# A change to a kernel

A Trainium2 kernel in raw Bass. Each change is traced through the code before it is run; then its result is given, and at the end why.

## The inputs

From the reference program:

~~~python
kernel_name = 'mk_early_fusion_embed_d2_tok_img768_r4_f64e65'
~~~

The reference program's inputs, by name, type and shape:

~~~text
x: float32 [8, 2, 128, 128]
x_txt: int32 [8, 128]
mask_BS_i2_0: int32 [8, 128]
L0_tok_proj_w: float32 [192, 512]
L0_tok_proj_b: float32 [192]
L0_tok_pos_emb: float32 [1, 64, 192]
L0_txt_token_table: float32 [8000, 192]
L0_txt_segm_table: float32 [3, 192]
L0_attn_W_biv: float32 [192, 192]
L0_attn_b_biv: float32 [192]
L0_attn_W_decay: float32 [1, 192]
L0_attn_b_decay: float32 [1]
L0_attn_W_in: float32 [192, 192]
L0_attn_b_in: float32 [192]
L0_ffn_router_w: float32 [192, 8]
L0_ffn_router_b: float32 [8]
L0_ffn_w1: float32 [8, 192, 288]
L0_ffn_b1: float32 [8, 288]
L0_ffn_w2: float32 [8, 288, 192]
L0_ffn_b2: float32 [8, 192]
L1_attn_qkv_w: float32 [576, 192]
L1_attn_proj_w: float32 [192, 192]
L1_attn_proj_b: float32 [192]
L1_ffn_ln_gamma: float32 [192]
L1_ffn_ln_beta: float32 [192]
L1_ffn_router_w: float32 [192, 8]
L1_ffn_w1: float32 [8, 192, 768]
L1_ffn_w2: float32 [8, 768, 192]
~~~

## The kernel

This version passes the check below. Parts that the changes do not touch are left out, as marked.

~~~python
from contextlib import ExitStack
import numpy as np
import concourse.bass as bass
from concourse import mybir
F32 = mybir.dt.float32
I32 = mybir.dt.int32
U32 = mybir.dt.uint32
ALU = mybir.AluOpType
ACT = mybir.ActivationFunctionType
AX = mybir.AxisListType.X
P = 128
B, NPATCH, NTXT, D = 8, 64, 128, 192
T = NPATCH + NTXT
NTOK = B * T
NJ = NTOK // P
NPJ = B * NPATCH // P
KC = 96
NK = D // KC
# ... lines 19 to 22 left out
NE = 8
TOPK = 2
NA = TOPK * NJ
NT = NTOK * TOPK // P + NE - 1
HID0, HID1 = 288, 768
HC0, HC1 = 96, 128
NH, HD = 12, 16
ROWS = NTOK + P
EPS = 1e-5
TCH = 64
NCHUNK = T // TCH
RING = 4
TWO_PI = 2.0 * np.pi
C1 = 6.28125
# ... lines 37 to 44 stand in the diff
C_EPS, C_HPI, C_PART = C_PAD + 1, C_PAD + 2, C_PAD + 3
NCONST = C_PART + 1
def build(nc, x, out):
    ctx = ExitStack()
    with ctx:
        def sb(name, shape, dt=F32):
            return ctx.enter_context(nc.sbuf_tensor(name, shape, dt))
        def sem(name):
            return ctx.enter_context(nc.semaphore(name))
        class Chain:
            def __init__(self, eng, s):
                self.eng, self.sem, self.n = eng, s, 0
            def __call__(self, ins):
                self.n += 1
                ins.then_inc(self.sem, 1)
                self.eng.wait_ge(self.sem, self.n)
# ... lines 61 to 63 left out
        con = sb("con", [P, NCONST])
        ident = con[:, C_ID:C_ID + P]
# ... lines 66 to 69 left out
        xn = sb("xn", [P, NJ, D])
        a1 = sb("a1", [P, NJ, D])
        xT = sb("xT", [KC + 1, NK, NTOK])
        st = sb("st", [P, NJ, 6])
        mv = sb("mv", [P, NJ, 2])
        std = sb("std", [P, NJ])
        rstd = sb("rstd", [P, NJ])
        nmr = sb("nmr", [P, NJ])
        ids = sb("ids", [P, B], I32)
        ids2 = sb("ids2", [P, B], I32)
# ... lines 80 to 86 stand in the diff
        lgs = sb("lgs", [P, NJ, NE])
        mx = sb("mx", [P, NJ, 8])
        ix = sb("ix", [P, NJ, 8], U32)
        ex = sb("ex", [P, NJ, NE + 2])
        idxf = sb("idxf", [P, NJ, 2])
        oh = sb("oh", [P, 2, NJ, NE])
        msk = sb("msk", [P, NJ, NE])
        gate = sb("gate", [P, 2, NJ])
        sm = sb("sm", [P, 3, NJ])
        rt = sb("rt", [P, 4, NE * NJ])
        te = sb("te", [P, 4, NE])
# ... lines 98 to 105 left out
        xTs = sb("xTs", [KC + 1, 2, NK, P])
# ... lines 107 to 109 left out
        def carve(reg, n):
            nonlocal o
            o += n
            return reg[:, o - n:o]
# ... lines 114 to 130 left out
        patchT = carve(reg1, 4 * PD).rearrange("p (k t) -> p k t", k=4)
        projT = carve(reg1, 4 * D).rearrange("p (k n) -> p k n", k=4)
        lab = carve(reg1, B * NTXT)[0:NSEG, :].bitcast(I32)
        lab2 = carve(reg1, B * NTXT)[0:NSEG, :].bitcast(I32)
        lab3 = carve(reg1, B * NTXT)[0:NSEG, :].bitcast(I32)
        ohl = carve(reg1, B * NTXT)[0:NSEG, :]
        zero = a1[:, 0, :]
        NR2 = NE * NK * HID0 + NE * (HID0 // HC0) * D
        reg2 = sb("reg2", [P, NR2])
        o = 0
        w1a = carve(reg2, NE * NK * HID0)[0:KC + 1, :].rearrange("p (e k f) -> p e k f", e=NE, k=NK)
        w2a = carve(reg2, NE * (HID0 // HC0) * D)[0:KC + 1, :].rearrange("p (e c n) -> p e c n", e=NE, n=D)
# ... lines 143 to 157 stand in the diff
        xs = carve(reg3, RING * D).rearrange("p (s n) -> p s n", s=RING)
        ys = carve(reg3, RING * D).rearrange("p (s n) -> p s n", s=RING)
        bank = [ctx.enter_context(nc.psum_tensor(f"bank{i}", [P, 512], F32)) for i in range(8)]
        ld_con = sem("ld_con"); ld_lab = sem("ld_lab"); ld_ids = sem("ld_ids"); ld_seg = sem("ld_seg")
        ld_patch = sem("ld_patch"); ld_pos = sem("ld_pos"); ld_wst = sem("ld_wst")
        ld_ffn0 = sem("ld_ffn0"); ld_attn = sem("ld_attn"); ld_ffn1 = sem("ld_ffn1"); ld_rt = sem("ld_rt")
        zero_ready = sem("zero_ready"); zero_done = sem("zero_done"); bzero_done = sem("bzero_done")
        ids_ready = sem("ids_ready"); ohl_ready = sem("ohl_ready")
        gath = [sem(f"gath{q}") for q in range(4)]
        patch_mm = sem("patch_mm"); seg_mm = sem("seg_mm")
# ... lines 168 to 175 stand in the diff
        rk_ready = sem("rk_ready"); y_ready = sem("y_ready"); trig_ready = sem("trig_ready")
        m_ready = sem("m_ready")
        scanned = sem("scanned"); back_mm = sem("back_mm")
        xd_written = sem("xd_written")
        lg_mm = sem("lg_mm"); ex_in = sem("ex_in"); ex_out = sem("ex_out"); msk_ready = sem("msk_ready")
        rank_mm = sem("rank_mm"); one_ready = sem("one_ready"); inv_mm = sem("inv_mm")
        route_done = sem("route_done")
        gidx_ready = sem("gidx_ready"); sidx_ready = sem("sidx_ready")
        xs_ready = [sem(f"xs_ready{s}") for s in range(RING)]
        scat = [sem(f"scat{s}") for s in range(RING)]
# ... lines 186 to 197 stand in the diff
                     for b in range(B)]
            pairs.append((dv[:, NPATCH:T, :].rearrange("b t n -> t b n"), buf[:, NPJ:NJ, :]))
            return pairs
        def prep_angle(eng, ns, link, c):
            tt, ts = ns.tensor_tensor, ns.tensor_scalar
            eng.wait_ge(sq_ready, c + 1)
            link(tt(th[:, 0], sq[:, 0], sq[:, 1], ALU.add))
            tt(th[:, 0], th[:, 0], sq[:, 2], ALU.add).then_inc(th2_ready, 1)
            eng.wait_ge(th_ready, c + 1)
            link(ts(yy[:, 0], th[:, 1], float(1.0 / TWO_PI), MAGIC, ALU.mult, ALU.add))
            ts(nn[:, 0], yy[:, 0], MAGIC, -C1, ALU.subtract, ALU.mult)
            link(ts(nn[:, 1], yy[:, 0], MAGIC, -C2, ALU.subtract, ALU.mult))
# ... lines 210 to 239 left out
        def trig_of(act, link, c):
# ... lines 241 to 244 left out
            nc.scalar.activation(th[:, 1], th[:, 0], ACT.Sqrt).then_inc(th_ready, 1)
# ... lines 246 to 248 left out
            nc.scalar.activation(trig[:, 2], trig[:, 1], ACT.Sin, bias=con[:, C_HPI:C_HPI + 1],
                                 scale=-1.0).then_inc(trig_ready, 1)
        def recip_of(dve, V, link, c):
            dve.wait_ge(th_ready, c + 1)
            link(V.tensor_scalar(rk[:, 0], th[:, 1], 1e-8, None, ALU.max))
            V.reciprocal(rk[:, 0], rk[:, 0]).then_inc(rk_ready, 1)
        @block.sync
        def _(sp):
            sp.dma_start(con[:, :], x["consts"]).then_inc(ld_con, 16)
            sp.dma_start(patchT, x["patchT"].rearrange("(k p) t -> p k t", p=P)).then_inc(ld_patch, 16)
            sp.dma_start(projT, x["projT"].rearrange("(k p) n -> p k n", p=P)).then_inc(ld_patch, 16)
            for k in range(NK):
                sp.dma_start(wst[0:KC, k, :, :], x["wst"][k * KC:(k + 1) * KC, :, :]).then_inc(ld_wst, 16)
            sp.dma_start(wst[KC:KC + 1, 1, :, :], x["wst_b"]).then_inc(ld_wst, 16)
            sp.wait_ge(xn_ready, NJ)
            sp.wait_ge(zero_ready, 1)
            for l in range(2):
                for p in range(2):
                    sp.dma_start(acc[l][p].rearrange("(a p) n -> p a n", p=P),
                                 zero.unsqueeze(1).to_broadcast([P, ROWS // P, D])).then_inc(zero_done, 16)
            sp.dma_start(xd[NTOK:ROWS, :], zero).then_inc(zero_done, 16)
            for e in range(NE):
                sp.dma_start(w1a[0:KC, e, :, :], x["w1a"][e].rearrange("(k p) f -> p k f", p=KC)).then_inc(ld_ffn0, 16)
                sp.dma_start(w2a[0:KC, e, :, :], x["w2a"][e].rearrange("(c p) n -> p c n", p=KC)).then_inc(ld_ffn0, 16)
            sp.dma_start(w1a[KC:KC + 1, :, 1, :], x["b1a"].rearrange("(a e) f -> a e f", a=1)).then_inc(ld_ffn0, 16)
            sp.dma_start(w2a[KC:KC + 1, :, 2, :], x["b2a"].rearrange("(a e) n -> a e n", a=1)).then_inc(ld_ffn0, 16)
            def write_rows(n):
                for dst, src in tok_rows(xd, xn, sp, None):
                    sp.dma_start(dst, src).then_inc(xd_written, 16)
            def load_acc(l):
                for s in range(RING):
                    sp.wait_ge(scat[s], 16 * (sum(1 for i in range(NT) if i % RING == s) * (l + 1)))
                for p, buf in enumerate((xn, a1)):
                    for dr, sbuf in tok_rows(acc[l][p], buf, sp, None):
                        sp.dma_start(sbuf, dr).then_inc(acc_ld[p], 16)
            sp.wait_ge(xn_ready, 2 * NJ)
            write_rows(0)
            sp.wait_ge(h_ready, 2)
            for e in range(NE):
                sp.wait_ge(g2_mm, 3 * e + 1)
# ... lines 289 to 295 stand in the diff
            for dr, sbuf in tok_rows(out, h, sp, None):
                sp.dma_start(dr, sbuf).then_inc(stored, 16)
            sp.wait_ge(stored, 16 * 9)
        @block.gpsimd
        def _(pool):
# ... lines 301 to 303 left out
            for b in range(B):
                pool.indirect_dma_start(xn[:, NPJ + b, :], None, x["table"],
# ... lines 306 to 310 left out
            def expert_dma(l):
# ... lines 312 to 323 left out
                def scatter(iv, s):
# ... lines 325 to 332 left out
                    pool.indirect_dma_start(acc[l][s % 2],
                                            bass.IndirectOffsetOnAxis(ap=sidx[:, s:s + 1], axis=0),
                                            ys[:, s, :], None, compute_op=ALU.add).then_inc(scat[s], 16)
# ... lines 336 to 356 left out
        def _(act):
# ... lines 358 to 360 left out
            act.dma_start(segt[:, :], x["segm"]).then_inc(ld_seg, 16)
            act.dma_start(sinpos[:, :], x["sinpos"]).then_inc(ld_pos, 16)
            act.dma_start(bp[0:NPATCH, 0, :], x["pos"]).then_inc(ld_pos, 16)
            act.dma_start(bp[NPATCH:P, 0, :], x["pos"]).then_inc(ld_pos, 16)
            act.dma_start(bp[:, 1, :], x["projb"].partition_broadcast(P)).then_inc(ld_pos, 16)
# ... lines 366 to 390 stand in the diff
                    act.wait_ge(proj_mm, u + 1)
                    ps = bank[2 + u % 6]
                    if g == 0:
                        halves = [(0, 0, 0, NPATCH), (1, 256, 0, NPATCH)]
                    else:
                        halves = [(g - 1, 0, NPATCH, T)]
                    for k, (hf, col, t0, t1) in enumerate(halves):
                        n = NCH * (t1 - t0)
                        pr = slice(64 * hf, 64 * hf + 64)
                        if cc == 0:
                            ins = nc.scalar.activation(
                                dec[pr, :, t0:t1], ps[pr, col:col + n].rearrange("p (a t) -> p a t", a=NCH),
# ... lines 403 to 413 left out
            def experts(l, func, hid):
                def copy_g(iv, s, first=False):
                    if not first:
                        act.wait_ge(xs_ready[s], 16 * (per[s] * l + iv))
                    nc.scalar.activation(gidx[:, s:s + 1], idxs[:, bass.ds(iv * RING + s, 1)],
                                         ACT.Copy).then_inc(gidx_ready, 1)
                def copy_s(iv, s, first=False):
                    if not first:
                        act.wait_ge(scat[s], 16 * (per[s] * l + iv))
                    nc.scalar.activation(sidx[:, s:s + 1], idxs[:, bass.ds(iv * RING + s, 1)],
                                         ACT.Copy).then_inc(sidx_ready, 1)
# ... lines 425 to 450 left out
                last = NT // RING - 1
                with act.Fori(1, last) as iv:
                    for s in range(RING):
                        step(iv, s)
                for s in range(RING):
# ... lines 456 to 468 stand in the diff
        @block.vector
        def _(dve):
            link = Chain(dve, dve_self)
            V = nc.vector
            V.memset(xT[KC:KC + 1, 1, :], 1.0)
            V.memset(xTs[KC:KC + 1, :, 1, :], 1.0).then_inc(ones_ready, 1)
            dve.wait_ge(ld_lab, 16)
            dve.wait_ge(ld_con, 16)
            link(V.tensor_scalar(lab2, lab, 0, NSEG, ALU.is_lt, ALU.mult))
            link(V.tensor_tensor(lab3, lab, lab2, ALU.add))
            link(V.tensor_scalar(lab2, lab3, 0, NSEG - 1, ALU.max, ALU.min))
            V.tensor_scalar(ohl, lab2, con[0:NSEG, C_PART:C_PART + 1], None, ALU.is_equal).then_inc(ohl_ready, 1)
# ... lines 481 to 486 left out
            for q in range(2):
                dve.wait_ge(patch_mm, q + 1)
                last = V.tensor_tensor(h[:, 2 * q:2 * q + 2, :],
                                       bank[q][:, 0:2 * D].rearrange("p (a n) -> p a n", a=2),
                                       bp[:, 0:1, :].to_broadcast([P, 2, D]), ALU.add)
            for q in range(4):
                dve.wait_ge(seg_mm, q + 1)
                last = V.tensor_tensor(h[:, NPJ + 2 * q:NPJ + 2 * q + 2, :],
                                       bank[2 + q][:, 0:2 * D].rearrange("p (a n) -> p a n", a=2),
                                       sinpos[:, :].unsqueeze(1).to_broadcast([P, 2, D]), ALU.add)
            link(last)
            for q in range(4):
                dve.wait_ge(gath[q], 32)
# ... lines 500 to 521 stand in the diff
            def xt_evac(n):
                m = XT_PASS[n]
                for q in range(NPAIR):
# ... lines 525 to 538 stand in the diff
            link(V.memset(hist[:, 0, :, 0:3], 0.0))
            for g in range(3):
                for c in range(3):
                    u = 4 * g + c + 1
                    dve.wait_ge(proj_mm, u + 1)
                    ps = bank[2 + u % 6]
                    if g == 0:
                        halves = [(0, 0, 0, NPATCH), (1, 256, 0, NPATCH)]
                    else:
                        halves = [(g - 1, 0, NPATCH, T)]
# ... lines 549 to 558 left out
            def steps(t0, n):
                def one(t, k):
                    if k:
                        dve.wait_ge(scan_self, k)
                    V.tensor_tensor(prod.rearrange("p (a r c) -> p a r c", a=NCH, r=3), Mt[:, t],
                                    hist[:, t].unsqueeze(2).to_broadcast([P, NCH, 3, 4]),
                                    ALU.mult).then_inc(scan_self, 1)
                    dve.wait_ge(scan_self, k + 1)
                    V.tensor_reduce(hist[:, t + 1, :, 0:3],
                                    prod.rearrange("p (a r c) -> p a r c", a=NCH, r=3),
                                    AX, ALU.add).then_inc(scan_self, 1)
# ... lines 570 to 579 left out
            dve.wait_ge(scan_self, 2 * T)
# ... lines 581 to 591 left out
            dve.sem_inc(h_ready, 2)
            def route(l):
# ... lines 594 to 612 left out
                V.tensor_tensor(msk[:, :, :], oh[:, 0], oh[:, 1], ALU.add).then_inc(msk_ready, 1)
# ... lines 614 to 652 left out
                for k in range(2):
                    ks = slice(k * NJ, (k + 1) * NJ)
                    bk = [P, NJ, 32]
# ... lines 656 to 660 left out
                for k in range(4):
                    ks = slice(k * NA // 4, (k + 1) * NA // 4)
                    ba = [P, NA // 4, P]
                    V.tensor_tensor(oneA[:, ks, :], iota.unsqueeze(1).to_broadcast(ba),
                                    slf[:, 2, ks].unsqueeze(2).to_broadcast(ba), ALU.is_equal).then_inc(one_ready, 1)
# ... lines 666 to 679 left out
            def experts(l, hid, hc):
                nhc = hid // hc
                per = [sum(1 for i in range(NT) if i % RING == s) for s in range(RING)]
                def evac_x(i, p):
# ... lines 684 to 686 left out
                    dst = xTs[0:KC, p, :, :]
                    src = bank[p][0:KC, 0:2 * P].rearrange("p (k t) -> p k t", k=NK)
                    if l == 0:
                        V.tensor_copy(dst, src).then_inc(tx_ev, 1)
                    else:
                        V.tensor_scalar(dst[:, 0, :], src[:, 0, :], gb[:, 0, 0:1], gb[:, 1, 0:1], ALU.mult, ALU.add)
                        V.tensor_scalar(dst[:, 1, :], src[:, 1, :], gb[:, 0, 1:2], gb[:, 1, 1:2],
                                        ALU.mult, ALU.add).then_inc(tx_ev, 1)
# ... lines 695 to 703 left out
                def evac_y(iv, s, first=False):
# ... lines 705 to 708 left out
                    V.tensor_scalar(ys[:, s, :], bank[6][:, 0:D], gs[:, bass.ds(i, 1)], None,
                                    ALU.mult).then_inc(y_ev, 1)
# ... lines 711 to 723 left out
                for s in range(RING):
                    step(last, s, xx=last * RING + s + 2 < NT)
                for s in range(NT - (last + 1) * RING):
                    step(last + 1, s, xx=(last + 1) * RING + s + 2 < NT)
            def add_acc(l):
# ... lines 729 to 791 stand in the diff
            dve.sem_inc(fin_ready, 1)
        @block.tensor
        def _(pe):
            MM = nc.tensor.matmul
            def rows(k, biased=True):
                return KC + 1 if (k == NK - 1 and biased) else KC
            pe.wait_ge(ld_con, 16)
            pe.wait_ge(ld_patch, 32)
            for q in range(2):
                for jj in range(2):
                    j = 2 * q + jj
# ... lines 803 to 814 left out
            def transposes(n):
                m = XT_PASS[n]
                for q in range(NPAIR):
                    pe.wait_ge(xn_ready, (n - 1) * NJ + 2 * q + 2)
                    if m * NPAIR + q >= 2:
                        pe.wait_ge(xT_ready, m * NPAIR + q - 1)
                    for k in range(NK):
                        for jj in range(2):
                            ins = nc.tensor.transpose(bank[q % 2][0:KC, (2 * k + jj) * P:(2 * k + jj + 1) * P],
# ... lines 824 to 835 stand in the diff
            def ranks(l):
                pe.wait_ge(msk_ready, l + 1)
                m = msk[:, :, :].rearrange("p j e -> p (j e)")
                MM(bank[7][:, 96:192], con[:, C_TRI:C_TRI + P], m, start=True, stop=True)
                MM(bank[7][:, 192:288], con[:, C_ONE:C_ONE + P], m, start=True, stop=True).then_inc(rank_mm, 1)
                for a in range(NA):
                    if a % (NA // 4) == 0:
                        pe.wait_ge(one_ready, 4 * l + a // (NA // 4) + 1)
                    ins = MM(bank[6][:, 0:64], oneA[:, a, :], oneB[:, a, :, :].rearrange("p v q -> p (v q)"),
                             start=(a == 0), stop=(a == NA - 1))
                ins.then_inc(inv_mm, 1)
            def experts(l, hid, hc, w1, w2, biased):
# ... lines 848 to 875 left out
                def t_h(i):
# ... lines 877 to 879 left out
                    for c in range(nhc):
                        bk, col = (bank[4], c * P) if nhc <= 4 else (bank[4 + c // 3], (c % 3) * P)
# ... lines 882 to 895 left out
                pe.wait_ge(ld_ffn0 if l == 0 else ld_ffn1, 16 * (2 * NE + 2) if l == 0 else 16 * 2 * NE)
# ... lines 897 to 924 left out
            for g in range(3):
                pe.wait_ge(xT_ready, 2 * (g + 1))
# ... lines 927 to 941 left out
            for q in range(2):
                for c in range(3):
                    for a in range(2):
                        ins = MM(bank[q][NPATCH * a:NPATCH * (a + 1), c * P:(c + 1) * P],
                                 hist[:, 1:NPATCH + 1, 2 * q + a, c], ident, start=True, stop=True)
                ins.then_inc(back_mm, 1)
            for ch in range(NCH):
                for c in range(3):
                    ins = nc.tensor.transpose(bank[2 + ch][:, c * P:(c + 1) * P], hist[:, NPATCH + 1:T + 1, ch, c],
                                              ident)
                ins.then_inc(back_mm, 1)
            transposes(2)
# ... lines 954 to 1021 stand in the diff
def constants():
    c = np.zeros((P, NCONST), np.float32)
    p = np.arange(P)
    c[:, C_ID:C_ID + P] = np.eye(P)
    c[:, C_TRI:C_TRI + P] = p[:, None] < p[None, :]
# ... lines 1027 to 1032 stand in the diff
    for j in range(NJ):
        if j < NPJ:
            row = (2 * j + p // NPATCH) * T + p % NPATCH
        else:
            row = (j - NPJ) * T + NPATCH + p
        c[:, C_TOK + j] = row + 1
    c[:, C_PAD] = NTOK + 1 + p
    c[:, C_EPS] = EPS
    c[:, C_HPI] = np.pi / 2
    c[:, C_PART] = p
    pos = np.arange(NTXT, dtype=np.float32)[:, None]
# ... lines 1044 to 1047 left out
def kernel(**inp):
# ... lines 1049 to 1051 left out
    con, sinpos = constants()
# ... lines 1053 to 1091 left out
~~~

## The check

Each version is built for the chip and then run in the instruction-level simulator with its race detector on. The run must end, and the outputs must be finite and agree with the reference within bounds. A version can fail by a data race, a semaphore race, a deadlock, NaN or inf, wrong values, a read of memory that it has not written, or a refusal by the build. The simulator fills memory that was never written with NaN and refuses most reads of bytes that still belong to an earlier tile.

## Change 1, to the kernel above

~~~diff
--- before.py
+++ after.py
@@ -37,8 +37,9 @@
 C2 = TWO_PI - C1
 MAGIC = 1.5 * 2.0 ** 23
 PI_DOWN = 3.1415925
-C_ID, C_TRI, C_ONE, C_MASK, C_IOTA = 0, 128, 256, 384, 480
-C_THR = 608
+C_ID, C_TRI, C_ONE, C_IOTA, C_MASK = 0, P, 2 * P, 3 * P, 4 * P
+KV = KC + KC // HD
+C_THR = C_MASK + KV
 C_RST = C_THR + NJ
 C_TOK = C_RST + NE * NJ
 C_PAD = C_TOK + NJ
@@ -80,7 +81,9 @@
         segt = sb("segt", [NSEG, D])
         wst = sb("wst", [KC + 1, NK, 4, P])
         rw0 = sb("rw0", [KC + 1, NK, NE])
-        rw1 = sb("rw1", [KC, NK, NE])
+        rw1 = sb("rw1", [KC + 1, NK, NE])
+        rwg = sb("rwg", [KC + 1, NK, NE])
+        z = sb("z", [P, 3, NH])
         gb = sb("gb", [KC, 2, NK])
         qkvw = sb("qkvw", [KC, NK, 3 * D])
         prw = sb("prw", [KC + 1, NK, D])
@@ -143,15 +146,14 @@
         o = 0
         qT = carve(reg2, NK * NTOK)[0:KC, :].rearrange("p (g t) -> p g t", g=NK)
         kb = carve(reg2, NJ * D).rearrange("p (j n) -> p j n", j=NJ)
-        vb = carve(reg2, NJ * NK * (KC + 1)).rearrange("p (j g n) -> p j g n", j=NJ, g=NK)
-        kvm = carve(reg2, 2 * NK * KC)[0:KC, :].rearrange("p (i g n) -> p i g n", i=2, g=NK)
-        ksm = carve(reg2, 2 * NK * KC)[0:KC, :].rearrange("p (i g n) -> p i g n", i=2, g=NK)
-        rec = carve(reg2, NK * T)[0:KC, :].rearrange("p (g t) -> p g t", g=NK)
+        vb = carve(reg2, NJ * NK * KV).rearrange("p (j n) -> p j n", n=KV)
+        kvm = carve(reg2, 2 * 4 * KV)[0:KC, :].rearrange("p (i a n) -> p i a n", i=2, a=4)
         assert o <= NR2
         reg3 = sb("reg3", [P, NA * P])
         oneA = reg3[:, :].rearrange("p (a r) -> p a r", a=NA)
         oneB = a1[:, :, :].rearrange("p j n -> p (j n)")[:, 0:NA * 64].rearrange("p (a v q) -> p a v q", a=NA, v=2)
-        attT = reg3[0:KC + 1, 0:NK * NTOK].rearrange("p (g b t) -> p g b t", g=NK, b=B)
+        attT = reg3[0:KC + 1, 0:NK * NTOK].rearrange("p (g t) -> p g t", g=NK)
+        att = a1
         o = 0
         hact = carve(reg3, HID1)
         hTs = carve(reg3, HID1)
@@ -168,8 +170,11 @@
         ones_ready = sem("ones_ready")
         dve_self = sem("dve_self"); act_self = sem("act_self"); pool_self = sem("pool_self"); pool_turn = sem("pool_turn")
         scan_self = sem("scan_self")
-        var_ready = sem("var_ready"); std_ready = sem("std_ready"); rstd_ready = sem("rstd_ready")
-        xn_ready = sem("xn_ready"); xt_psum = sem("xt_psum"); xT_ready = sem("xT_ready")
+        var_ready = [sem("var_ready"), sem("var5_ready")]
+        std_ready = [sem("std_ready"), sem("std5_ready")]
+        rstd_ready = [sem("rstd_ready"), sem("rstd5_ready")]
+        xn_ready = sem("xn_ready"); xn5_ready = sem("xn5_ready")
+        xt_psum = sem("xt_psum"); xT_ready = sem("xT_ready")
         h_ready = sem("h_ready")
         proj_mm = sem("proj_mm"); ev_act = sem("ev_act"); ev_dve = sem("ev_dve")
         sq_ready = sem("sq_ready"); th2_ready = sem("th2_ready"); th_ready = sem("th_ready")
@@ -186,12 +191,25 @@
         tx_mm = sem("tx_mm"); tx_ev = sem("tx_ev"); g1_mm = sem("g1_mm"); act_done = sem("act_done")
         th_mm = sem("th_mm"); th_ev = sem("th_ev"); g2_mm = sem("g2_mm"); y_ev = sem("y_ev")
         acc_ld = [sem(f"acc_ld{g}") for g in range(2)]
-        kv_mm = sem("kv_mm"); kv_ev = sem("kv_ev"); q_mm = sem("q_mm"); q_ev = sem("q_ev")
+        kv_mm = sem("kv_mm"); k_ev = sem("k_ev"); v_ev = sem("v_ev"); q_mm = sem("q_mm"); q_ev = sem("q_ev")
+        bb_ready = sem("bb_ready"); bias_mm = sem("bias_mm"); rwg_ready = sem("rwg_ready")
         st_mm = sem("st_mm"); st_ev = sem("st_ev"); nd_mm = sem("nd_mm"); att_ready = sem("att_ready")
+        at_mm = sem("at_mm"); at_ev = sem("at_ev")
+        res_done = sem("res_done"); xt5_mm = sem("xt5_mm"); xT5_ready = sem("xT5_ready")
         pr_mm = sem("pr_mm"); fin_ready = sem("fin_ready"); stored = sem("stored")
         block = ctx.enter_context(nc.Block())
         NPAIR = NJ // 2
-        XT_PASS = {1: 0, 2: 1, 3: 2, 5: 3}
+        NBP = B // 2
+        XT_PASS = {1: 0, 2: 1, 3: 2}
+        def trio(i):
+            return [i, NPJ + 2 * i, NPJ + 2 * i + 1]
+        GROUPS = {n: [list(range(4 * g, 4 * g + 4)) for g in range(3)] for n in (1, 2, 3)}
+        GROUPS[4] = GROUPS[5] = [trio(i) for i in range(NBP)]
+        def ln_sem(n, g):
+            return (0, 3 * (n - 1) + g + 1) if n < 5 else (1, g + 1)
+        def ln_cols(n, g):
+            m = len(GROUPS[n][0])
+            return slice(m * g, m * g + m)
         def tok_rows(dram, buf, eng, s):
             dv = dram[0:NTOK, :].rearrange("(b t) n -> b t n", b=B)
             pairs = [(dv[b, 0:NPATCH, :], buf[NPATCH * (b % 2):NPATCH * (b % 2) + NPATCH, b // 2, :])
@@ -289,7 +307,7 @@
                 sp.dma_start(w1b[:, e, :, :], x["w1b"][e].rearrange("(k p) f -> p k f", p=KC)).then_inc(ld_ffn1, 16)
                 sp.dma_start(w2b[:, e, :, :], x["w2b"][e].rearrange("(c p) n -> p c n", p=HC1)).then_inc(ld_ffn1, 16)
             load_acc(0)
-            sp.wait_ge(xn_ready, 5 * NJ)
+            sp.wait_ge(xn5_ready, NJ)
             write_rows(1)
             load_acc(1)
             sp.wait_ge(fin_ready, 1)
@@ -366,25 +384,32 @@
             for k in range(NK):
                 rows = slice(k * KC, (k + 1) * KC)
                 act.dma_start(rw0[0:KC, k, :], x["rw0"][rows, :]).then_inc(ld_rt, 16)
-                act.dma_start(rw1[:, k, :], x["rw1"][rows, :]).then_inc(ld_rt, 16)
+                act.dma_start(rw1[0:KC, k, :], x["rw1"][rows, :]).then_inc(ld_rt, 16)
                 act.dma_start(qkvw[:, k, :], x["qkvT"][rows, :]).then_inc(ld_attn, 16)
                 act.dma_start(prw[0:KC, k, :], x["prT"][rows, :]).then_inc(ld_attn, 16)
             act.dma_start(rw0[KC:KC + 1, 1, :], x["rb0"]).then_inc(ld_rt, 16)
             act.dma_start(gb[:, :, :], x["gb"]).then_inc(ld_rt, 16)
             act.dma_start(prw[KC:KC + 1, 1, :], x["prb"]).then_inc(ld_attn, 16)
             act.wait_ge(ld_con, 16)
-            def ln(n, src, dst):
+            def ln_std(n, g):
+                w, m = ln_sem(n, g)
+                js = ln_cols(n, g)
+                act.wait_ge(var_ready[w], m)
+                nc.scalar.activation(std[:, js], mv[:, js, 1], ACT.Sqrt,
+                                     bias=con[:, C_EPS:C_EPS + 1]).then_inc(std_ready[w], 1)
+            def ln_norm(n, g, src):
+                w, m = ln_sem(n, g)
+                act.wait_ge(rstd_ready[w], m)
+                done = xn_ready if n < 5 else xn5_ready
+                for j, i in zip(GROUPS[n][g], range(NJ)[ln_cols(n, g)]):
+                    nc.scalar.activation(xn[:, j, :], src[:, j, :], ACT.Identity,
+                                         bias=nmr[:, i:i + 1], scale=rstd[:, i:i + 1]).then_inc(done, 1)
+            def ln(n):
                 for g in range(3):
-                    js = slice(4 * g, 4 * g + 4)
-                    act.wait_ge(var_ready, 3 * (n - 1) + g + 1)
-                    nc.scalar.activation(std[:, js], mv[:, js, 1], ACT.Sqrt,
-                                         bias=con[:, C_EPS:C_EPS + 1]).then_inc(std_ready, 1)
+                    ln_std(n, g)
                 for g in range(3):
-                    act.wait_ge(rstd_ready, 3 * (n - 1) + g + 1)
-                    for j in range(4 * g, 4 * g + 4):
-                        nc.scalar.activation(dst[:, j, :], src[:, j, :], ACT.Identity,
-                                             bias=nmr[:, j:j + 1], scale=rstd[:, j:j + 1]).then_inc(xn_ready, 1)
-            ln(1, h, xn)
+                    ln_norm(n, g, h)
+            ln(1)
             for g in range(3):
                 for cc in range(4):
                     u = 4 * g + cc
@@ -456,13 +481,39 @@
                     step(last, s, g=(last + 1) * RING + s < NT)
                 for s in range(NT - (last + 1) * RING):
                     step(last + 1, s, g=False, more=(last + 1) * RING + s + 1 < NT)
-            ln(2, h, xn)
+            ln(2)
             act.wait_ge(ex_in, 1)
             nc.scalar.activation(ex[:, :, :], ex[:, :, :], ACT.Exp).then_inc(ex_out, 1)
             experts(0, ACT.Gelu, HID0)
-            ln(3, h, xn)
-            ln(4, h, xn)
-            ln(5, xn, xn)
+            ln(3)
+            for u in range(NJ // 2):
+                act.wait_ge(kv_mm, u + 1)
+                nc.scalar.activation(vb[:, 4 * u:4 * u + 4, 0:KC],
+                                     bank[4 + u % 2][:, 0:2 * D].rearrange("p (a n) -> p a n", a=4),
+                                     ACT.Copy).then_inc(v_ev, 1)
+            def att_evac(i):
+                act.wait_ge(at_mm, i + 1)
+                t = NPJ + 2 * i
+                nc.scalar.activation(attT[0:KC, :, t * P:(t + 2) * P],
+                                     bank[5][0:KC, :].rearrange("p (g t) -> p g t", g=NK), ACT.Copy).then_inc(at_ev, 1)
+                nc.scalar.activation(attT[0:KC, :, i * P:(i + 1) * P],
+                                     bank[6][0:KC, 0:2 * P].rearrange("p (g t) -> p g t", g=NK),
+                                     ACT.Copy).then_inc(at_ev, 1)
+            att_evac(0)
+            ln_std(4, 0)
+            att_evac(1)
+            for i in range(NBP):
+                if i + 1 < NBP:
+                    ln_norm(4, i, h)
+                    ln_std(4, i + 1)
+                    if i + 2 < NBP:
+                        att_evac(i + 2)
+                    ln_std(5, i)
+                    ln_norm(5, i, xn)
+                else:
+                    ln_norm(4, i, h)
+                    ln_std(5, i)
+                    ln_norm(5, i, xn)
             act.wait_ge(ex_in, 2)
             nc.scalar.activation(ex[:, :, :], ex[:, :, :], ACT.Exp).then_inc(ex_out, 1)
             experts(1, ACT.Silu, HID1)
@@ -500,22 +551,25 @@
                 js = slice(NPJ + 2 * q, NPJ + 2 * q + 2)
                 last = V.tensor_tensor(h[:, js, :], h[:, js, :], xn[:, js, :], ALU.add)
             link(last)
-            def ln_start(src, g):
-                for j in range(4 * g, 4 * g + 4):
-                    last = V.bn_stats(st[:, j, :], src[:, j, :])
+            def ln_start(n, g, src):
+                w, _ = ln_sem(n, g)
+                cols = list(zip(GROUPS[n][g], range(NJ)[ln_cols(n, g)]))
+                for j, i in cols:
+                    last = V.bn_stats(st[:, i, :], src[:, j, :])
                 link(last)
-                for j in range(4 * g, 4 * g + 4):
-                    last = V.bn_aggr(mv[:, j, :], st[:, j, :])
-                last.then_inc(var_ready, 1)
+                for j, i in cols:
+                    last = V.bn_aggr(mv[:, i, :], st[:, i, :])
+                last.then_inc(var_ready[w], 1)
             def ln_end(n, g):
-                js = slice(4 * g, 4 * g + 4)
-                dve.wait_ge(std_ready, 3 * (n - 1) + g + 1)
+                w, m = ln_sem(n, g)
+                js = ln_cols(n, g)
+                dve.wait_ge(std_ready[w], m)
                 link(V.reciprocal(rstd[:, js], std[:, js]))
                 V.scalar_tensor_tensor(out=nmr[:, js], in0=mv[:, js, 0], scalar=-1.0, in1=rstd[:, js],
-                                       op0=ALU.mult, op1=ALU.mult).then_inc(rstd_ready, 1)
-            def ln(n, src):
+                                       op0=ALU.mult, op1=ALU.mult).then_inc(rstd_ready[w], 1)
+            def ln(n):
                 for g in range(3):
-                    ln_start(src, g)
+                    ln_start(n, g, h)
                     if g:
                         ln_end(n, g - 1)
                 ln_end(n, 2)
@@ -525,14 +579,8 @@
                     dve.wait_ge(xt_psum, m * NPAIR + q + 1)
                     src = bank[q % 2][0:KC, :].rearrange("p (k t) -> p k t", k=NK)
                     dst = xT[0:KC, :, 256 * q:256 * q + 256]
-                    if n == 5:
-                        for k in range(NK):
-                            last = V.tensor_scalar(dst[:, k, :], src[:, k, :], gb[:, 0, k:k + 1], gb[:, 1, k:k + 1],
-                                                   ALU.mult, ALU.add)
-                        last.then_inc(xT_ready, 1)
-                    else:
-                        V.tensor_copy(dst, src).then_inc(xT_ready, 1)
-            ln(1, h)
+                    V.tensor_copy(dst, src).then_inc(xT_ready, 1)
+            ln(1)
             xt_evac(1)
             V.memset(hist, 1.0)
             link(V.memset(prod, 0.0))
@@ -729,63 +777,113 @@
                 for p, buf in enumerate((xn, a1)):
                     dve.wait_ge(acc_ld[p], 16 * 9 * (l + 1))
                     link(V.tensor_tensor(h[:, :, :], h[:, :, :], buf[:, :, :], ALU.add))
-            ln(2, h)
+            ln(2)
             xt_evac(2)
             route(0)
             V.memset(hTs[KC:KC + 1, 0:3 * P], 1.0)
             experts(0, HID0, HC0)
             add_acc(0)
-            ln(3, h)
+            V.tensor_scalar(xTs[0:KC, 0, 0, :], con[0:KC, C_ONE:C_ONE + P], gb[:, 1, 0:1], None, ALU.mult)
+            V.tensor_scalar(xTs[0:KC, 0, 1, :], con[0:KC, C_ONE:C_ONE + P], gb[:, 1, 1:2], None,
+                            ALU.mult).then_inc(bb_ready, 1)
+            V.tensor_scalar(rwg[0:KC, 0, :], rw1[0:KC, 0, :], gb[:, 0, 0:1], None, ALU.mult)
+            V.tensor_scalar(rwg[0:KC, 1, :], rw1[0:KC, 1, :], gb[:, 0, 1:2], None, ALU.mult)
+            ln(3)
+            V.memset(vb[:, :, KC:KV], 1.0)
+            V.memset(attT[KC:KC + 1, 1, :], 1.0)
             xt_evac(3)
-            V.memset(vb[:, :, :, KC:KC + 1], 1.0)
-            link(V.memset(attT[KC:KC + 1, 1, :, :], 1.0))
-            for j in range(NJ):
-                dve.wait_ge(kv_mm, j + 1)
-                V.tensor_scalar(kb[:, j, :], bank[2 + j % 4][:, 0:D], 0.0, float(HD) ** -0.5, ALU.max, ALU.add)
-                V.tensor_copy(vb[:, j, :, 0:KC], bank[2 + j % 4][:, D:2 * D].rearrange("p (g n) -> p g n", g=NK)
-                              ).then_inc(kv_ev, 1)
-            for u in range(6):
+            dve.wait_ge(bias_mm, 1)
+            V.tensor_copy(rwg[KC:KC + 1, 1, :], bank[7][KC:KC + 1, 0:NE]).then_inc(rwg_ready, 1)
+            def kv_evac(u):
+                dve.wait_ge(kv_mm, u + 1)
+                V.tensor_scalar(kb[:, 2 * u:2 * u + 2, :], bank[2 + u % 2][:, 0:2 * D].rearrange("p (j n) -> p j n", j=2),
+                                0.0, float(HD) ** -0.5, ALU.max, ALU.add).then_inc(k_ev, 1)
+            def q_evac(u):
                 g, m = u // 2, u % 2
                 dve.wait_ge(q_mm, u + 1)
                 V.tensor_scalar(qT[:, m, 512 * g:512 * g + 512], bank[u % 2 + 6][0:KC, :], 0.0,
                                 float(HD) ** -0.5, ALU.max, ALU.add).then_inc(q_ev, 1)
-            mask = con[0:KC, C_MASK:C_MASK + KC]
-            def state(b):
-                dve.wait_ge(st_mm, b + 1)
-                ps = bank[b % 2][0:KC, 0:2 * (KC + 1)].rearrange("p (g n) -> p g n", g=NK)
-                if b >= 2:
-                    dve.wait_ge(nd_mm, b - 1)
-                V.tensor_tensor(kvm[:, b % 2], ps[:, :, 0:KC], mask.unsqueeze(1).to_broadcast([KC, NK, KC]), ALU.mult)
-                V.tensor_scalar(ksm[:, b % 2, 0], mask, ps[:, 0, KC:KC + 1], None, ALU.mult)
-                V.tensor_scalar(ksm[:, b % 2, 1], mask, ps[:, 1, KC:KC + 1], None, ALU.mult).then_inc(st_ev, 1)
-            def ratio(b):
-                dve.wait_ge(nd_mm, b + 1)
-                num = bank[2 + 2 * (b % 2)][0:KC, 0:NK * T].rearrange("p (g t) -> p g t", g=NK)
-                den = bank[3 + 2 * (b % 2)][0:KC, 0:NK * T].rearrange("p (g t) -> p g t", g=NK)
-                link(V.tensor_scalar(rec, den, 1e-6, None, ALU.add))
-                link(V.reciprocal(rec, rec))
-                ins = V.tensor_tensor(attT[0:KC, :, b, :], num, rec, ALU.mult)
-                ins.then_inc(att_ready, 1)
-                dve.wait_ge(att_ready, b + 1)
+            def state(i):
+                dve.wait_ge(st_mm, i + 1)
+                if i >= 2:
+                    dve.wait_ge(nd_mm, i - 1)
+                V.tensor_tensor(kvm[:, i % 2], bank[0][0:KC, 0:4 * KV].rearrange("p (a n) -> p a n", a=4),
+                                con[0:KC, C_MASK:C_MASK + KV].unsqueeze(1).to_broadcast([KC, 4, KV]),
+                                ALU.mult).then_inc(st_ev, 1)
+            def ratio(i):
+                dve.wait_ge(nd_mm, i + 1)
+                txt = bank[2 + 2 * (i % 2)][:, 0:4 * KV].rearrange("p (a n) -> p a n", a=4)
+                pat = bank[3][:, 0:2 * KV].rearrange("p (a n) -> p a n", a=2)
+                hg = KC // HD
+                zz = z[:, :, :].rearrange("p j (a n) -> p (j a) n", n=hg)
+                V.tensor_scalar(zz[:, 2:6], txt[:, :, KC:KV], 1e-6, None, ALU.add)
+                link(V.tensor_scalar(zz[:, 0:2], pat[:, :, KC:KV], 1e-6, None, ALU.add))
+                link(V.reciprocal(z[:, :, :], z[:, :, :]))
+                t = NPJ + 2 * i
+                for lo, n, ps, dst in ((0, 2, pat, att[:, i:i + 1, :]), (2, 4, txt, att[:, t:t + 2, :])):
+                    V.tensor_tensor(dst.rearrange("p j (a n e) -> p (j a) n e", n=hg, e=HD),
+                                    ps[:, :, 0:KC].rearrange("p a (n e) -> p a n e", e=HD),
+                                    zz[:, lo:lo + n].unsqueeze(3).to_broadcast([P, n, hg, HD]),
+                                    ALU.mult).then_inc(att_ready, 1)
+                dve.wait_ge(att_ready, 2 * i + 2)
+            def add_att(i):
+                dve.wait_ge(pr_mm, i + 1)
+                t = NPJ + 2 * i
+                V.tensor_tensor(h[:, i, :], h[:, i, :], bank[1][:, 0:D], ALU.add).then_inc(h_ready, 1)
+                V.tensor_tensor(h[:, t:t + 2, :], h[:, t:t + 2, :],
+                                bank[7][:, 0:2 * D].rearrange("p (j n) -> p j n", j=2), ALU.add).then_inc(h_ready, 1)
+                dve.wait_ge(h_ready, 2 + 2 * i + 2)
+                ln_start(4, i, h)
+            def residual(i):
+                dve.wait_ge(xn_ready, 3 * NJ + 3 * i + 3)
+                t = NPJ + 2 * i
+                ln_start(5, i, xn)
+                V.tensor_tensor(h[:, i, :], h[:, i, :], xn[:, i, :], ALU.add)
+                V.tensor_tensor(h[:, t:t + 2, :], h[:, t:t + 2, :], xn[:, t:t + 2, :], ALU.add).then_inc(res_done, 1)
+            def xt5_evac(i):
+                dve.wait_ge(xt5_mm, i + 1)
+                t = NPJ + 2 * i
+                b0, b1 = (bank[0], bank[2]) if i % 2 == 0 else (bank[3], bank[4])
+                V.tensor_copy(xT[0:KC, :, t * P:(t + 2) * P], b0[0:KC, :].rearrange("p (k t) -> p k t", k=NK))
+                V.tensor_copy(xT[0:KC, :, i * P:(i + 1) * P],
+                              b1[0:KC, 0:2 * P].rearrange("p (k t) -> p k t", k=NK)).then_inc(xT5_ready, 1)
+            for g in range(2):
+                kv_evac(2 * g)
+                kv_evac(2 * g + 1)
+                q_evac(2 * g)
+                q_evac(2 * g + 1)
             state(0)
-            for b in range(B):
-                if b + 1 < B:
-                    state(b + 1)
-                ratio(b)
-            for j in range(NJ):
-                dve.wait_ge(pr_mm, j + 1)
-                last = V.tensor_tensor(h[:, j, :], h[:, j, :], bank[6 + j % 2][:, 0:D], ALU.add)
-                last.then_inc(h_ready, 1)
-            dve.wait_ge(h_ready, 2 + NJ)
-            ln(4, h)
-            for g in range(3):
-                dve.wait_ge(xn_ready, 3 * NJ + 4 * g + 4)
-                js = slice(4 * g, 4 * g + 4)
-                V.tensor_tensor(h[:, js, :], h[:, js, :], xn[:, js, :], ALU.add)
-                ln_start(xn, g)
-            for g in range(3):
-                ln_end(5, g)
-            xt_evac(5)
+            kv_evac(4)
+            kv_evac(5)
+            ratio(0)
+            state(1)
+            q_evac(4)
+            q_evac(5)
+            ratio(1)
+            state(2)
+            add_att(0)
+            ratio(2)
+            state(3)
+            ln_end(4, 0)
+            add_att(1)
+            ratio(3)
+            residual(0)
+            ln_end(4, 1)
+            ln_end(5, 0)
+            add_att(2)
+            residual(1)
+            ln_end(4, 2)
+            ln_end(5, 1)
+            add_att(3)
+            residual(2)
+            ln_end(4, 3)
+            ln_end(5, 2)
+            xt5_evac(0)
+            residual(3)
+            xt5_evac(1)
+            ln_end(5, 3)
+            xt5_evac(2)
+            xt5_evac(3)
             route(1)
             experts(1, HID1, HC1)
             add_acc(1)
@@ -824,12 +922,15 @@
                                                       xn[:, 2 * q + jj, k * KC:(k + 1) * KC], ident)
                     ins.then_inc(xt_psum, 1)
             def logits(l):
-                rw, biased = (rw0, True) if l == 0 else (rw1, False)
+                rw = (rw0, rwg)[l]
                 pe.wait_ge(ld_rt, 16 * 6)
-                for j in range(NJ):
-                    pe.wait_ge(xT_ready, (1 if l == 0 else 3) * NPAIR + j // 2 + 1)
+                for i, j in enumerate(range(NJ) if l == 0 else [j for g in GROUPS[5] for j in g]):
+                    if l == 0:
+                        pe.wait_ge(xT_ready, NPAIR + j // 2 + 1)
+                    else:
+                        pe.wait_ge(xT5_ready, i // 3 + 1)
                     for k in range(NK):
-                        r = rows(k, biased)
+                        r = rows(k)
                         ins = MM(bank[7][:, j * NE:(j + 1) * NE], xT[0:r, k, j * P:(j + 1) * P], rw[0:r, k, :],
                                  start=(k == 0), stop=(k == NK - 1))
                 ins.then_inc(lg_mm, 1)
@@ -954,68 +1055,123 @@
             logits(0)
             ranks(0)
             experts(0, HID0, HC0, w1a, w2a, True)
+            pe.wait_ge(bb_ready, 1)
+            for k in range(NK):
+                ins = MM(bank[7][:, 0:NE], xTs[0:KC, 0, k, :], rw1[0:KC, k, :], start=(k == 0), stop=(k == NK - 1))
+            ins.then_inc(bias_mm, 1)
             transposes(3)
             pe.wait_ge(ld_attn, 16 * 5)
-            for j in range(NJ):
-                pe.wait_ge(xT_ready, 2 * NPAIR + j // 2 + 1)
-                if j >= 4:
-                    pe.wait_ge(kv_ev, j - 3)
-                for k in range(NK):
-                    ins = MM(bank[2 + j % 4][:, 0:2 * D], xT[0:KC, k, j * P:(j + 1) * P], qkvw[:, k, D:3 * D],
-                             start=(k == 0), stop=(k == NK - 1))
+            def kv_mms(u):
+                pe.wait_ge(xT_ready, 2 * NPAIR + u + 1)
+                if u >= 2:
+                    pe.wait_ge(k_ev, u - 1)
+                    pe.wait_ge(v_ev, u - 1)
+                for w in range(2):
+                    for jj in range(2):
+                        j = 2 * u + jj
+                        for k in range(NK):
+                            ins = MM(bank[2 + 2 * w + u % 2][:, jj * D:(jj + 1) * D], xT[0:KC, k, j * P:(j + 1) * P],
+                                     qkvw[:, k, (1 + w) * D:(2 + w) * D], start=(k == 0), stop=(k == NK - 1))
                 ins.then_inc(kv_mm, 1)
-            for u in range(6):
+            def q_mms(u):
                 g, m = u // 2, u % 2
                 if u >= 2:
                     pe.wait_ge(q_ev, u - 1)
+                if u == 1:
+                    pe.wait_ge(rwg_ready, 1)
                 for k in range(NK):
                     ins = MM(bank[u % 2 + 6][0:KC, :], qkvw[:, k, m * KC:(m + 1) * KC],
                              xT[0:KC, k, 512 * g:512 * g + 512], start=(k == 0), stop=(k == NK - 1))
                 ins.then_inc(q_mm, 1)
-            def sums(b):
-                if b >= 2:
-                    pe.wait_ge(st_ev, b - 1)
-                ph = slice(NPATCH * (b % 2), NPATCH * (b % 2) + NPATCH)
-                for g in range(NK):
-                    o_ = bank[b % 2][0:KC, g * (KC + 1):(g + 1) * (KC + 1)]
-                    MM(o_, kb[:, NPJ + b, g * KC:(g + 1) * KC], vb[:, NPJ + b, g, :], start=True, stop=False)
-                    ins = MM(o_, kb[ph, b // 2, g * KC:(g + 1) * KC], vb[ph, b // 2, g, :], start=False, stop=True)
+            def sums(i):
+                pe.wait_ge(k_ev, 3 + i)
+                pe.wait_ge(v_ev, 3 + i)
+                if i == 0:
+                    pe.wait_ge(xT_ready, 3 * NPAIR)
+                else:
+                    pe.wait_ge(st_ev, i)
+                for a in range(2):
+                    b = 2 * i + a
+                    ph = slice(NPATCH * a, NPATCH * a + NPATCH)
+                    for g in range(NK):
+                        o_ = bank[0][0:KC, (2 * a + g) * KV:(2 * a + g + 1) * KV]
+                        MM(o_, kb[:, NPJ + b, g * KC:(g + 1) * KC], vb[:, 2 * (NPJ + b) + g, :], start=True, stop=False)
+                        ins = MM(o_, kb[ph, i, g * KC:(g + 1) * KC], vb[ph, 2 * i + g, :], start=False, stop=True)
                 ins.then_inc(st_mm, 1)
-            def numden(b):
-                pe.wait_ge(st_ev, b + 1)
-                if b >= 2:
-                    pe.wait_ge(att_ready, b - 1)
-                for w, m in enumerate((kvm, ksm)):
-                    o_ = bank[2 + 2 * (b % 2) + w]
+            def numden(i):
+                pe.wait_ge(st_ev, i + 1)
+                pe.wait_ge(q_ev, 2 * (1 + i // 2) + 2)
+                if i == 0:
+                    pe.wait_ge(k_ev, 6)
+                    pe.wait_ge(v_ev, 6)
+                else:
+                    pe.wait_ge(att_ready, 2 * i - 1)
+                for a in range(2):
                     for g in range(NK):
-                        MM(o_[0:KC, g * T:g * T + NPATCH], m[:, b % 2, g, :], qT[:, g, NPATCH * b:NPATCH * (b + 1)],
-                           start=True, stop=True)
-                        ins = MM(o_[0:KC, g * T + NPATCH:(g + 1) * T], m[:, b % 2, g, :],
-                                 qT[:, g, 512 + NTXT * b:512 + NTXT * (b + 1)], start=True, stop=True)
+                        q0 = P * i + NPATCH * a
+                        MM(bank[3][NPATCH * a:NPATCH * (a + 1), g * KV:(g + 1) * KV], qT[:, g, q0:q0 + NPATCH],
+                           kvm[:, i % 2, 2 * a + g, :], start=True, stop=True)
+                for a in range(2):
+                    for g in range(NK):
+                        q0 = P * (NPJ + 2 * i + a)
+                        ins = MM(bank[2 + 2 * (i % 2)][:, (2 * a + g) * KV:(2 * a + g + 1) * KV], qT[:, g, q0:q0 + P],
+                                 kvm[:, i % 2, 2 * a + g, :], start=True, stop=True)
                 ins.then_inc(nd_mm, 1)
-            pe.wait_ge(kv_ev, NJ)
-            pe.wait_ge(q_ev, 6)
-            sums(0)
-            for b in range(B):
-                if b + 1 < B:
-                    sums(b + 1)
-                numden(b)
-            for j in range(NJ):
-                if j == 0:
-                    pe.wait_ge(att_ready, B)
-                if j >= 2:
-                    pe.wait_ge(h_ready, 2 + j - 1)
-                if j < NPJ:
-                    parts = [(slice(NPATCH * a, NPATCH * (a + 1)), attT[:, :, 2 * j + a, 0:NPATCH])
-                             for a in range(2)]
+            def t_trio(src, i, b0, b1):
+                for k in range(NK):
+                    for a in range(2):
+                        nc.tensor.transpose(b0[0:KC, (2 * k + a) * P:(2 * k + a + 1) * P],
+                                            src[:, NPJ + 2 * i + a, k * KC:(k + 1) * KC], ident)
+                    ins = nc.tensor.transpose(b1[0:KC, k * P:(k + 1) * P], src[:, i, k * KC:(k + 1) * KC], ident)
+                return ins
+            def t_att(i):
+                pe.wait_ge(att_ready, 2 * i + 2)
+                if i == 0:
+                    pe.wait_ge(q_ev, 6)
                 else:
-                    parts = [(slice(0, P), attT[:, :, j - NPJ, NPATCH:T])]
-                for pr, a in parts:
+                    pe.wait_ge(at_ev, 2 * i)
+                t_trio(att, i, bank[5], bank[6]).then_inc(at_mm, 1)
+            def out_proj(i):
+                pe.wait_ge(at_ev, 2 * i + 2)
+                if i:
+                    pe.wait_ge(h_ready, 2 + 2 * i)
+                for n, (bk, j) in enumerate(zip((bank[1][:, 0:D], bank[7][:, 0:D], bank[7][:, D:2 * D]), trio(i))):
                     for g in range(NK):
-                        ins = MM(bank[6 + j % 2][pr, 0:D], a[0:rows(g), g], prw[0:rows(g), g, :],
+                        ins = MM(bk, attT[0:rows(g), g, j * P:(j + 1) * P], prw[0:rows(g), g, :],
                                  start=(g == 0), stop=(g == NK - 1))
                 ins.then_inc(pr_mm, 1)
-            transposes(5)
+            for g in range(2):
+                kv_mms(2 * g)
+                kv_mms(2 * g + 1)
+                q_mms(2 * g)
+                q_mms(2 * g + 1)
+            sums(0)
+            kv_mms(4)
+            kv_mms(5)
+            numden(0)
+            sums(1)
+            q_mms(4)
+            q_mms(5)
+            t_att(0)
+            numden(1)
+            sums(2)
+            out_proj(0)
+            t_att(1)
+            numden(2)
+            sums(3)
+            out_proj(1)
+            t_att(2)
+            numden(3)
+            out_proj(2)
+            t_att(3)
+            out_proj(3)
+            for i in range(NBP):
+                pe.wait_ge(xn5_ready, 3 * i + 3)
+                if i == 0:
+                    pe.wait_ge(att_ready, 2 * NBP)
+                elif i >= 2:
+                    pe.wait_ge(xT5_ready, i - 1)
+                t_trio(xn, i, *((bank[0], bank[2]) if i % 2 == 0 else (bank[3], bank[4]))).then_inc(xt5_mm, 1)
             logits(1)
             ranks(1)
             experts(1, HID1, HC1, w1b, w2b, False)
@@ -1027,6 +1183,7 @@
     c[:, C_ONE:C_ONE + P] = 1.0
     e = np.arange(KC)
     c[:KC, C_MASK:C_MASK + KC] = e[:, None] // HD == e[None, :] // HD
+    c[:KC, C_MASK + KC:C_MASK + KV] = e[:, None] // HD == np.arange(KC // HD)[None, :]
     c[:, C_IOTA:C_IOTA + P] = p[None, :]
     c[:, C_THR:C_THR + NJ] = P * np.arange(NJ)[None, :]
     c[:, C_RST:C_RST + NE * NJ] = (np.arange(NE * NJ) % NJ != 0)[None, :]
~~~

### Trace

1. Hunks in order.
 - Constants: C_IOTA and C_MASK swap, KV = 96 + 6 = 102, C_THR = 614.
 - SBUF: rw1 gains a row; rwg and z are new.
 - Carves: vb becomes [P, 24, 102], kvm [96, 2, 4, 102]; ksm and rec go; attT is flat; att = a1.
 - Semaphores: LN ones split for pass 5; k_ev, v_ev, at_mm, xt5_mm and others are new; GROUPS and trio are new.
 - SP: waits on xn5_ready.
 - ACT: ln split, v evacuation, att_evac, interleaved LN 4 and 5.
 - DVE: generic LN, bias fold, state, ratio, add_att, residual, xt5_evac.
 - PE: logits(1) on rwg, bias matmul, reworked attention, trio transposes.
 - constants(): mask columns KC..KV.

2. Sizes. NR2 = 4608 + 4608 = 9216 elements. The new carve is 3072 + 2304 + 24·102 (2448) + 816 = 8640, so the assert holds. attT needs 3072 of NA·P = 3072. A PSUM group of 4·102 = 408 fp32 fits a bank of 512, and 2·D = 384 fits. SBUF growth is a few hundred bytes.

3. Bias fold. DVE fills `xTs[0:KC, 0, k, :]` with beta; PE waits `bb_ready` and multiplies by rw1, giving beta@rw1 in all 128 partitions of bank 7. DVE copies partition 96 into `rwg[KC:KC+1, 1, :]`. Start 96 is the same quadrant on both sides. Is rwg row 96 at k=0 or the new row of rw1 ever read? rows(0) = 96, and rw1 is sliced 0:KC, so no. Is bank 7 overwritten too soon? `q_mms(1)` waits `rwg_ready`. The old scaled xT equals the scaled weights, and xT row 96 stays one. Experts(0) is finished before xTs is reused, because add_acc waits on `acc_ld`, behind scat.

4. K/V stage. kv_mms(u) puts K in bank 2+u%2 and V in 4+u%2; u=2 waits k_ev 1 and v_ev 1, u=5 waits 4 and 4. Each 192-column accumulation closes before the next starts, so the bank-wide clearing of bits stated on the Trainium skill's PSUM page loses nothing. Bank columns are (jj, g), and vb slots 4u..4u+3 are 2j+g: they match. q_mms(0) needs xT for j 0..3; kv_mms(1) waited 14. For g=2, kv_mms(5) waited 18.

5. sums(i). i=0 reads j=4,5 from u=2 and waits k_ev 3, v_ev 3; i=3 waits 6. Bank 0 was last read in xt_evac(3), closed by `xT_ready` 18; later sums wait st_ev i. The ones columns are memset by DVE before kv_evac, so k_ev orders them. ACT writes disjoint columns.

6. numden(i). kvm slot reuse: state(2) waits nd_mm 1. Queries: i=1 reads text columns up to 1023 and waits q_ev 4; i=2 reaches 1280 and waits 6. Could bank 3 be written while DVE still reads it? ratio(i-1) reads pat in its denominators and its first product, whose increment makes att_ready 2i-1; that is exactly the wait. Its remaining product reads the text bank, which is the other of 2 and 4. The text bank from ratio(i-2) needs 2i-2, covered. At i=0, k_ev 6 and v_ev 6 free banks 2, 3 and 4.

7. ratio operands. z as [P, 6, 6]: 0:2 is patch, 2:6 is text in order 2a+g. The merged destination strides are 192 = 2·96. Products have three free dims, 4×6×16 for text and 2×6×16 for patch, with one PSUM input. `link` precedes the reciprocal and follows it; the earlier tensor_scalar is ahead in the FIFO. z is rewritten only after the wait for att_ready 2i+2. Values: masked K-sum columns give the head's denominator, and epsilon is added before the reciprocal, as before.

8. Transposes and projection. t_att(0) waits att_ready 2 and q_ev 6, freeing bank 6; bank 5 is free by v_ev 6. Later ones wait at_ev 2i, the prior pair of reads. The bank layout (2k+a)·P agrees with att_evac. out_proj(0) uses bank 1 (xT_ready 18) and bank 7 (q_ev 6); out_proj(i) waits h_ready 2+2i, both adds of i-1. attT row 96 is memset before all this, and ld_attn counts 5 loads.

9. Does the interleaving deadlock? DVE reaches add_att(0) after state(2): PE has numden(1), sums(2), then out_proj(0), needing at_ev 2 from ACT's att_evac(0), which is first after the v copies. ACT then takes ln_std(4,0) at var 10 and att_evac(1). DVE does ratio(2), state(3), and ln_end(4,0) at std 10; add_att(1) needs at_ev 4, available.
 ACT i=0: ln_norm(4,0), ln_std(4,1) at var 11, att_evac(2) at at_mm 3, ln_std(5,0). DVE: ratio(3), residual(0) at xn_ready 39, ln_end(4,1), ln_end(5,0); each is already produced.
 add_att(2) needs at_ev 6, present. Middle trip: residual(1) at 42, ACT att_evac(3), ln_std(5,1), then DVE ln_end(5,1); add_att(3) needs at_ev 8, present.
 Last: ln_std(4,3) at var 13, residual(2) at 45, ln_end(4,3), ln_end(5,2), xt5_evac(0), residual(3) at 48, ln_end(5,3) at std5 4, xt5_evac(3). Every wait is met.

10. Shared statistics. Passes 4 and 5 use the same columns 3i..3i+2. residual(i) rewrites st and mv after xn_ready 36+3i+3, by which time ACT has read mv, rstd and nmr of pass 4. For i=1, `residual(1)` comes after ln_end(4,1). ACT rewrites std for pass 5 after var5, which follows DVE's reciprocal. In-place xn: ACT writes after rstd5, issued behind both residual adds on DVE's FIFO. h is changed in residual only after ACT's pass-4 read. res_done has no waiter; later users of h are behind DVE itself.

11. xt5 banks. Even i uses 0 and 2, odd 3 and 4. att_ready 8 covers ratio(2) and ratio(3); st_ev 4 covers bank 0; i≥2 waits xT5_ready i-1. logits(1) writes bank 7 after xT5_ready 1, which DVE raises after add_att(3). Its loop ends at i//3+1 = 4. Bank 6 for ranks(1) is free by at_ev 8. Route(1) overwrites attT and att with oneA and oneB only after pr_mm 4 and the xt5 waits. SP's write_rows(1) waits xn5_ready 12.

12. The lines of route and the experts' inner steps are left out and unaltered; their semaphores keep their totals. No fault was found. The riskiest new access is numden(i) writing bank 3 while ratio(i-1) is under way, closed by `pe.wait_ge(att_ready, 2 * i - 1)` and the patch product coming first. The forecast is a pass, with residual risk in unseen lines.

Verdict before the run: it passes the check (chance of passing: 86 in 100).

### Result

The version failed with a data race.

~~~text
PsumBankConflict: PSUM bank conflict (core 0): PE WRITE(bank0) and the earlier PE WRITE(bank0) both use PSUM bank 0, partitions 0-31, and nothing orders them: the earlier instruction is PE instruction #550 and engine PE is only synchronized with PE instructions through #534. PSUM collision: two Tensor Engine matmuls from different row tiles (stationary operands at SBUF partitions 0 and 64, tiling mode 64x128) write the same PSUM bank quadrant (partitions 0-95 and 0-95) without ordering. The PE array runs different row tiles of one tiling mode concurrently; on trn2 this is NRT error 1004 (PSUM_COLLISION) at 4 or more fp32 columns per matmul and silently wrong sums at 1-2 columns.
Prior Instruction I-4486 :  PE Matmult out=[dt.float32@bank0_set+102:[[512, 96], [1, 102]]] in=[dt.float32@reg2_set+5478:[[9216, 64], [1, 102]], dt.float32@reg2_set+3168:[[9216, 64], [1, 96]]] start_tensor_calc=False stop_tensor_calc=True tile_size=(64, 128) tile_position=(0, 0) 
Current Instruction I-4488 :  PE Matmult out=[dt.float32@bank0_set+204:[[512, 96], [1, 102]]] in=[dt.float32@reg2_set+595200:[[9216, 64], [1, 102]], dt.float32@reg2_set+592896:[[9216, 64], [1, 96]]] start_tensor_calc=False stop_tensor_calc=True tile_size=(64, 128) tile_position=(64, 0) 
~~~

## Trying a fix

The message names two TensorE writes to bank 0, partitions 0-95. I-4486 writes column 102, so `2 * a + g` is 1: a=0, g=1, with `ph` at partitions 0-63. I-4488 writes column 204: a=1, g=0, with `ph` at 64-127. Both are `kb[ph, i, ...]` matmuls of `sums`. Before the change `bank[b % 2]` kept the halves in two banks; the new `o_` puts both in `bank[0]`. The full-height matmul between them does not order them, as PE is synchronized only through #534. PE needs a completion wait between a=0 and a=1. Splitting banks would clash with `bank[1]` in `out_proj` and split the merged read in `state`. Between trips `st_ev` already orders the halves; the other changed matmuls start at partition 0 and take at least 96 rows.

~~~diff
--- before.py
+++ after.py
@@ -195,4 +195,5 @@
         bb_ready = sem("bb_ready"); bias_mm = sem("bias_mm"); rwg_ready = sem("rwg_ready")
         st_mm = sem("st_mm"); st_ev = sem("st_ev"); nd_mm = sem("nd_mm"); att_ready = sem("att_ready")
+        st_half = sem("st_half")
         at_mm = sem("at_mm"); at_ev = sem("at_ev")
         res_done = sem("res_done"); xt5_mm = sem("xt5_mm"); xT5_ready = sem("xT5_ready")
@@ -1098,4 +1099,7 @@
                         MM(o_, kb[:, NPJ + b, g * KC:(g + 1) * KC], vb[:, 2 * (NPJ + b) + g, :], start=True, stop=False)
                         ins = MM(o_, kb[ph, i, g * KC:(g + 1) * KC], vb[ph, 2 * i + g, :], start=False, stop=True)
+                    if a == 0:
+                        ins.then_inc(st_half, 1)
+                        pe.wait_ge(st_half, i + 1)
                 ins.then_inc(st_mm, 1)
             def numden(i):
~~~

The last a=0 matmul raises `st_half`, and PE waits for i + 1 before any a=1 matmul, so the two row tiles cannot overlap. Each of the four calls adds one count, and every next increment follows the previous wait, so neither a deadlock nor a semaphore race arises. `st_mm` keeps its totals. One semaphore is added, and no memory. The remaining risk is a second fault in the reworked attention or in left-out lines; the printed waits held on recounting, so a pass is likely. Chance of passing: 87 in 100.

The patched version passed the check.

The pass confirms that the completion wait on `st_half` orders the two row tiles; the patched version was not run on a chip. It cures the fault and keeps the merged bank. What it gives up is any overlap inside `sums` between the a=0 matmuls and the a=1 ones, including the full-height a=1, g=0 matmul. The wait could also stand just after that matmul, before its patch matmul; no run tested this.

## Why change 1 failed

The rule, in the message and on the Trainium skill's PSUM page, is that different row tiles of one tiling mode must not write one bank and quadrant unordered; disjoint columns do not help. Before the change, `b % 2` chose both rows and bank, so each bank met one row tile. The page records error 1004 and wrong sums. Whether the full-height matmul separates this pair on a chip is unclear.

The trace in hindsight. Step 5 missed the fault. The waits it lists for bank 0 hold, but they only show who had read the bank before: "Bank 0 was last read in xt_evac(3), closed by `xT_ready` 18; later sums wait st_ev i". It did not look at the start partition of the stationary operand, nor at the order of matmuls inside one `sums` call.

`ph = slice(NPATCH * a, NPATCH * a + NPATCH)` stands beside `o_ = bank[0][0:KC, ...]`, and the removed `o_ = bank[b % 2][0:KC, ...]` showed that the old bank followed the rows.

Step 2 counted 4·102 = 408 columns as fitting a bank and raised no other limit on merging two banks. Step 12 then ranked bank 3 in `numden` as the riskiest access, where the stationary operand `qT` always starts at partition 0. The semaphore counts recounted in steps 4, 6 and 9 agree with the code, and the patched version keeps those waits as they were.

To carry over. When a change merges matmul outputs from several PSUM banks into one, list the start partition and row count of each contraction. Different row tiles of one tiling mode that write the same bank and quadrant need separate banks, or a wait or an explicit drain between them, even at disjoint columns.
